# A change to a kernel

A Trainium2 kernel in raw Bass. Each change is traced through the code before it is run; then its result is given, and at the end why.

## The inputs

From the reference program:

~~~python
kernel_name = 'mk_prb_d2_jaxref_r8_62faa0'
~~~

The reference program's inputs, by name, type and shape:

~~~text
L0_attn_encoding: float32 [4, 1024, 128]
L0_attn_R: float32 [128, 128]
L0_ffn_gate_w: float32 [16, 128]
L0_ffn_w_gate: float32 [16, 128, 64]
L0_ffn_w_up: float32 [16, 128, 64]
L0_ffn_w_down: float32 [16, 64, 128]
L0_ffn_ws_gate: float32 [128, 64]
L0_ffn_ws_up: float32 [128, 64]
L0_ffn_ws_down: float32 [64, 128]
L1_attn_w_q: float32 [128, 128]
L1_attn_s_q: float32 []
L1_attn_b_q: float32 [128]
L1_attn_w_k: float32 [128, 128]
L1_attn_s_k: float32 []
L1_attn_b_k: float32 [128]
L1_attn_w_v: float32 [128, 128]
L1_attn_s_v: float32 []
L1_attn_b_v: float32 [128]
L1_attn_w_o: float32 [128, 128]
L1_attn_s_o: float32 []
L1_attn_b_o: float32 [128]
L1_ffn_g1: float32 [128]
L1_ffn_g2: float32 [128]
L1_ffn_w_down: float32 [128, 64]
L1_ffn_wq: float32 [64, 64]
L1_ffn_wk: float32 [64, 64]
L1_ffn_wv: float32 [64, 64]
L1_ffn_w_up: float32 [64, 128]
L1_ffn_router_w: float32 [128, 8]
L1_ffn_w1: float32 [8, 128, 256]
L1_ffn_w2: float32 [8, 256, 128]
L1_ffn_w3: float32 [8, 128, 256]
~~~

## The kernel

This version passes the check below. Parts that the changes do not touch are left out, as marked.

~~~python
from contextlib import ExitStack
import numpy as np
import concourse.bass as bass
from concourse import mybir
F32 = mybir.dt.float32
BF16 = mybir.dt.bfloat16
ALU = mybir.AluOpType
ACT = mybir.ActivationFunctionType
AX_X = mybir.AxisListType.X
P = 128
B, S, D = 4, 1024, 128
T = S // P
HALF = 512
HEADS = 16
PARTS = 3
HD = 8
HF = HD + 1
HDC = 4
# ... lines 19 to 22 left out
GROUPS = HEADS // GH
GR = GH * PARTS * HF
# ... lines 25 to 27 left out
MR = GH * PARTS
E0, M0 = 16, 64
E1, M1 = 8, 256
L = 64
C0 = (E0 + 1) * M0 // P + 1
# ... lines 33 to 72 left out
class Steps:
    def __init__(self, eng, sem, base):
        self.eng, self.sem, self.base, self.n = eng, sem, base, 0
    def done(self, ins):
        ins.then_inc(self.sem, 1)
        self.n += 1
    def wait(self):
        self.eng.wait_ge(self.sem, self.base + self.n)
def build(nc, h):
    with ExitStack() as ctx:
        def sb(name, cols, dt=F32):
            return ctx.enter_context(nc.sbuf_tensor(name, [P, cols], dt))
        def sem(name):
            return ctx.enter_context(nc.semaphore(name))
# ... lines 87 to 97 left out
        ident_f = const_f[:, 0:P]
# ... lines 99 to 121 left out
        x_b = sb("x_b", S)
        xn = sb("xn", S)
        xnT = sb("xnT", S)
        x1 = sb("x1", S)
        res = sb("res", S)
        qkv = sb("qkv", 3 * S)
# ... lines 128 to 134 left out
        stats = sb("stats", T * 6)
# ... lines 136 to 144 left out
        nmax0 = sb("nmax0", T)
# ... lines 146 to 148 left out
        slot = lambda n: buf[:, n * S:(n + 1) * S]
        p0 = [slot(0), slot(1)]
        pT0 = slot(2)
        encR = slot(3)
        sg = [slot(4)[:, 0:HALF], slot(4)[:, HALF:]]
        gu = [slot(5)[:, 0:HALF], slot(5)[:, HALF:]]
        hid = [slot(6)[:, 0:HALF], slot(6)[:, HALF:]]
        yT = slot(7)
        routeT = kT[:, 0:S]
        tT = qT[:, 0:2 * S].bitcast(F32)
        rest = slot(0)
        small = slot(1)[:, 0:6 * T * E0]
        spin_a, spin_b = slot(1), slot(2)
        cT, qk_c, turned = slot(3), slot(4), slot(5)
        q_turn = slot(6)[0:GR, 0:HALF].bitcast(BF16)
        k_turn = slot(6)[0:GR, HALF:].bitcast(BF16)
# ... lines 165 to 171 stand in the diff
        mT = k_tok[:, 0:HALF].bitcast(BF16)
        v_c = k_tok[:, HALF:]
        q_parts_c, k_parts_c = x_b[:].bitcast(BF16), xnT[:].bitcast(BF16)
# ... lines 175 to 185 left out
        def splits(kind):
            hd = (HD, HDC)[kind]
            sources = (heads4(q_tok), heads4(k_tok)) if kind == 0 else (turned4[:, :, 0:HEADS, :], turned4[:, :, HEADS:, :])
            left = [ap[:, 0:HEADS * T * hd].rearrange("p (t n d) -> p t n d", t=T, d=hd) for ap in (rest, k_rest)]
            parts = [lambda part, to=to: to[:, :, part, 0:hd].rearrange("p (t n) d -> p t n d", t=T)
                     for to in ((qp, kp), (qpc, kpc))[kind]]
            return list(zip(sources, left, parts))
        ps = [ctx.enter_context(nc.psum_tensor(f"ps{n}", [P, S], F32)) for n in range(4)]
        names = """first_in weights_in x_in out_stored setup_done var0_ready std0_ready var_ready std_ready
# ... lines 195 to 201 stand in the diff
        s = {n: sem(n) for n in names}
        block = ctx.enter_context(nc.Block())
# ... lines 204 to 210 stand in the diff
        FRONT = LOGITS + 1
        ROUTES = 5
        AHEAD = 10
        FRONT_PS = 3
        Y_BANK, SPREAD_BANK, LOGIT_BANK = 4, 5, 2
        def front_stages(step):
            count = FRONT + ROUTES - AHEAD
            return [AHEAD + k for k in range(count) if k * 2 * C1 // count == step]
        QKV_C_BANKS = (2, 3, 6, 7)
        PIECES = [[(j, t, half, lo, min(lo + HALF, (t + 1) * P if causal else S))
                   for j in range(GH) for t in range(T) for half, lo in enumerate(range(0, (t + 1) * P if causal else S, HALF))]
                  for causal in (False, True)]
        UNITS = [[(kc, j, max(kc * P, half * HALF) if causal else half * HALF, (half + 1) * HALF)
                  for kc in range(T) for j in range(GH) for half in range(2) if not (causal and kc * P >= (half + 1) * HALF)]
                 for causal in (False, True)]
        NP, NU = [len(p) for p in PIECES], [len(u) for u in UNITS]
# ... lines 227 to 243 left out
        TURNS = 2 * GH + 1
        def plan(kind, g):
# ... lines 246 to 249 left out
            first, last = (kind, g) == (0, 0), (kind, g) == (1, GROUPS - 1)
            after = kind if g < GROUPS - 1 else 1
            pieces = [] if last else [("piece", i) for i in range(NP[after])]
            end = [("values", 0), ("values", 1), ("outputs", 0), ("outputs", 1)] if not first else []
# ... lines 254 to 272 left out
        def _(sp):
            loads = [(const_b[:], h["const_b"]), (const_f[:], h["const_f"]), (R_w[:], h["R"]), (gate0[:], h["gate0"]),
                     (wg0[:], h["wg0"]), (wu0[:], h["wu0"]), (wd0[:, 0:(C0 - 1) * D], h["wd0a"]), (wd0[0:M0, (C0 - 1) * D:], h["wd0b"]),
                     (wqkv[:], h["wqkv"]), (wo[:], h["wo"]), (scale4[:], h["scale4"].partition_broadcast(P)),
                     (bias4[:], h["bias4"].partition_broadcast(P)), (g1[:], h["g1"]), (g2[:], h["g2"].partition_broadcast(P)),
                     (w_down[:], h["w_down"]), (wqkv1[0:L, :], h["wqkv1"]), (w_up[0:L, :], h["w_up"]), (router[:], h["router"]),
                     (wg1[:], h["wg1"]), (wu1[:], h["wu1"]), (wd1[:], h["wd1"])]
            x_view = h["x"].rearrange("b (t p) d -> b p t d", p=P)
            out_view = h["out"].rearrange("b (t p) d -> b p t d", p=P)
            sp.dma_start(x_b[:].rearrange("p (t d) -> p t d", d=D), x_view[0]).then_inc(s["x_in"], 16)
            assert len(loads) == N_FIRST + N_WEIGHTS
# ... lines 284 to 290 stand in the diff
                for kind, features in enumerate((HF, HFC)):
                    a = 2 * b + kind
                    with sp.Fori(0, GROUPS) as g:
                        sp.wait_ge(s["mt_ready"], a * GROUPS + g + 1)
                        for j in range(GH):
                            rows = slice(features - 1, features + 2 * PARTS * features, PARTS * features)
                            sp.dma_start(qT[rows, bass.ds((g * GH + j) * S, S)], mT[j * PARTS:(j + 1) * PARTS, :]).then_inc(s["m_rows"], 16)
            with sp.Fori(0, B - 1) as b:
                max_rows(b)
                sp.wait_ge(s["qc_psum"], (b + 1) * GROUPS * TURNS)
                sp.dma_start(x_b[:].rearrange("p (t d) -> p t d", d=D),
# ... lines 302 to 305 left out
            sp.wait_ge(s["out_stored"], 16 * B + 16)
        @block.gpsimd
        def _(pool):
            with pool.Fori(0, B) as b:
                for kind, (ready, values, hd) in enumerate(((1, v_tok, HD), (2, v_c, HDC))):
                    a = 2 * b + kind
                    with pool.Fori(0, GROUPS) as g:
                        pool.wait_ge(s["left_done"], (2 * b + ready) * 2 * (PARTS - 1))
                        pool.wait_ge(s["pv_done"], CREDIT + (a * GROUPS + g) * T)
                        pool.tensor_copy(v_st[:, :, :, 0:hd], values.rearrange("p (t n) -> p t n", t=T)
                                         [:, :, bass.ds(g * GH * hd, GH * hd)].rearrange("p t (j c) -> p t j c", c=hd)).then_inc(s["v_staged"], 1)
        @block.vector
        def _(dve):
            dve.memset(v_ones[:], 0.0).then_inc(s["max_done"], CREDIT)
# ... lines 320 to 326 stand in the diff
            dve.wait_ge(s["pv_done"], CREDIT)
            dve.memset(rt[:, :, 0, E0:E0 + 1], 1.0).then_inc(s["setup_done"], 1)
            dve.memset(v_st[:, :, :, HD:HF], 1.0).then_inc(s["setup_done"], 1)
# ... lines 330 to 338 stand in the diff
                st.done(dve.tensor_tensor(apart, even, odd, ALU.subtract))
                st.done(dve.tensor_tensor(variances, field[:, :, 2], field[:, :, 5], ALU.add))
                st.wait()
                st.done(dve.tensor_scalar(means, means, 0.5, None, ALU.mult))
                st.done(dve.scalar_tensor_tensor(apart, apart, 0.25, apart, ALU.mult, ALU.mult))
                st.wait()
                st.done(dve.scalar_tensor_tensor(variances, variances, 1.0 / D, apart, ALU.mult, ALU.add))
                st.wait()
            field = stats[:].rearrange("p (t k) -> p t k", k=6)
            means, variances, apart = (mv[:, n * T:(n + 1) * T] for n in range(3))
            def inverse_deviation(st, root_done, count, dst=rstd):
# ... lines 350 to 363 stand in the diff
                eq, key, hot1, left = view(2), view(3), view(4), view(5)
                col = lambda k: tops[:, k * T:(k + 1) * T]
                wide = lambda c: c.unsqueeze(2).to_broadcast([P, T, experts])
                order = rev.unsqueeze(1).to_broadcast([P, T, experts])
                def best(src, value):
                    st.done(dve.tensor_reduce(value, src, AX_X, ALU.max))
                    st.wait()
                    st.done(dve.tensor_tensor(eq, src, wide(value), ALU.is_equal))
                    st.wait()
                    st.done(dve.tensor_tensor(key, eq, order, ALU.mult))
                def first_of_equals(hot):
                    st.done(dve.tensor_reduce(col(4), key, AX_X, ALU.max))
                    st.wait()
                    st.done(dve.tensor_tensor(hot, key, wide(col(4)), ALU.is_equal))
                for step in steps:
                    st.wait()
                    if step == 0:
                        best(score, col(2))
                    elif step == 1:
                        first_of_equals(hot1)
                        st.wait()
                        st.done(dve.scalar_tensor_tensor(left, hot1, -4.0, score, ALU.mult, ALU.add))
                    elif step == 2:
                        best(left, col(3))
                    elif step == 3:
                        first_of_equals(eq)
                        st.wait()
                        st.done(dve.tensor_tensor(hot1, hot1, eq, ALU.add))
                        st.done(dve.scalar_tensor_tensor(col(5), col(2), eps, col(3), ALU.add, ALU.add))
                        st.wait()
                        st.done(dve.tensor_tensor(key, hot1, score, ALU.mult))
                        st.done(dve.reciprocal(col(6), col(5)))
                    else:
                        st.done(dve.scalar_tensor_tensor(left, key, scale, wide(col(6)), ALU.mult, ALU.mult))
                        st.wait()
                        for part in range(PARTS):
                            dst = rt[:, :, part, 0:experts]
                            ins = dve.tensor_copy(dst, left)
                            if part == PARTS - 1:
                                ins.then_inc(s["route_ready"], 1)
                                break
                            st.done(ins)
# ... lines 406 to 412 stand in the diff
                    m = hid_rows(n % chunks)
                    dve.wait_ge(s["sg_ready"], k + 1)
                    dve.tensor_tensor(gu[n % 2][0:m, :], sg[n % 2][0:m, :], ps[n % 2][0:m, HALF:], ALU.mult).then_inc(s["gu_ready"], 1)
                    if base + n >= 2:
                        dve.wait_ge(s["down_done"], k - 1)
# ... lines 418 to 423 stand in the diff
                        else:
                            front_routes(beside, stage - FRONT, route_steps)
            def front(b, stage):
                t, part = divmod(stage - TILES, 3)
# ... lines 428 to 434 stand in the diff
                    normalise(x_b, xn0, "x_norm_ready")
                elif TILES <= stage < LOGITS and part == 0:
                    dve.wait_ge(s["s0_psum"], b * T + t + 1)
                    dve.tensor_reduce(nmax0[:, t:t + 1], ps[FRONT_PS][:, 0:(t + 1) * P], AX_X, ALU.max, negate=True).then_inc(s["max0_ready"], 1)
                elif TILES <= stage < LOGITS and part == 2:
                    dve.wait_ge(s["p0_ready"], b * T + t + 1)
                    st.done(dve.reciprocal(rsum[:, t:t + 1], sum0[:, t:t + 1]))
                    st.wait()
                    dve.wait_ge(s["o0_psum"], b * T + t + 1)
                    dve.scalar_tensor_tensor(x0[:, t * D:(t + 1) * D], ps[FRONT_PS][:, 0:D], rsum[:, t:t + 1],
                                             x_b[:, t * D:(t + 1) * D], ALU.mult, ALU.add).then_inc(s["o0_used"], 1)
            LN_STEPS = 14
            def front_routes(b, step, st):
                e0, score = small[:, 0:T * E0], small[:, T * E0:2 * T * E0]
                if step == 0:
                    dve.wait_ge(s["e_ready"], 2 * b + 1)
                    st.done(dve.tensor_scalar(e0, e0, 1.0, None, ALU.add))
                    st.wait()
# ... lines 453 to 458 left out
            def batch(b, last):
                st = Steps(dve, s["dve_steps"], b * DVE_STEPS)
                def left_of(kind, part):
                    n = 2 * b + kind
                    for u, (src, left, parts) in enumerate(splits(kind)):
                        dve.wait_ge(s["part_done"], 2 * (PARTS * n + part) + u + 1)
                        if part:
                            dve.wait_ge(s["left_done"], 2 * ((PARTS - 1) * n + part - 1) + u + 1)
                        dve.tensor_tensor(left, left if part else src, parts(part), ALU.subtract).then_inc(s["left_done"], 1)
                def piece(kind, g, i):
                    j, t, half, lo, hi = PIECES[kind][i]
# ... lines 470 to 473 left out
                def maxima(kind, g):
                    G = (2 * b + kind) * GROUPS + g
                    ms = Steps(dve, s["m_steps"], G * M_STEPS)
                    dve.wait_ge(s["max_done"], CREDIT + pieces_before(b, kind, g) + NP[kind])
# ... lines 478 to 480 left out
                    ms.wait()
                    ms.done(dve.tensor_copy(mp[:, :, :, 0], m))
                    ms.wait()
                    ms.done(dve.tensor_tensor(r, m, mp[:, :, :, 0], ALU.subtract))
                    ms.wait()
                    ms.done(dve.tensor_copy(mp[:, :, :, 1], r))
                    ms.wait()
                    ms.done(dve.tensor_tensor(r, r, mp[:, :, :, 1], ALU.subtract))
                    ms.wait()
# ... lines 490 to 493 left out
                def stack_keys(g, m):
                    dve.wait_ge(s["kc_psum"], (b * GROUPS + g) * TURNS + m + 1)
                    if m == 0:
                        dst, src = k_turn_c, side_bank(g, "k", m)[0:GR, :].bitcast(BF16)
                    else:
                        at = g * GH * S + (m - 1) * HALF
                        dst, src = kT[:, at:at + HALF], side_bank(g, "k", m)
                    dve.tensor_scalar(dst, src, 1.0, None, ALU.mult).then_inc(s["kc_ready"], 1)
                def beside(kind, g, step):
# ... lines 503 to 513 left out
                def attentions(following):
# ... lines 515 to 519 left out
                    beside(0, 0, 0)
                    with dve.Fori(1, GROUPS - 1) as g:
                        beside(0, g, 1)
                    beside(0, GROUPS - 1, GROUPS - 1)
                    for g in range(GROUPS):
                        beside(1, g, g)
                    if following is not None:
# ... lines 527 to 529 left out
                def outputs(G, g, kind):
                    hd, dst = ((HD, heads_out), (HDC, heads_c))[kind]
                    dve.wait_ge(s["ot_psum"], G + 1)
                    o = bank(SIDE_BANK)[:, 0:T * OC].rearrange("p (t j c) -> p t j c", j=GH, c=HF)
                    inv = rsum_g[:].rearrange("p (t j) -> p t j", j=GH)
                    dve.reciprocal(inv, o[:, :, :, HD]).then_inc(s["rsum_done"], 1)
# ... lines 536 to 547 stand in the diff
                st.wait()
                st.done(dve.tensor_tensor(var[:], var[:], variances, ALU.mult))
                st.wait()
                dve.tensor_scalar(var[:], var[:], EPS, None, ALU.add).then_inc(s["var_ready"], 1)
                st.done(dve.memset(qp[:, :, :, HD:HF], 0.0))
                for t in range(T):
                    dve.wait_ge(s["qkv_psum"], T * b + t + 1)
                    for n, dst in enumerate((q_tok, k_tok, v_tok)):
                        ins = dve.scalar_tensor_tensor(dst[:, t * D:(t + 1) * D], bank(t % 2)[:, n * D:(n + 1) * D], scale4[:, n:n + 1],
                                                       bias4[:, n * D:(n + 1) * D], ALU.mult, ALU.add)
                    ins.then_inc(s["qkv_used"], 1)
                dve.wait_ge(s["qkv_used"], T * b + T)
# ... lines 560 to 562 left out
                dve.wait_ge(s["qkv_c_psum"], b + 1)
# ... lines 564 to 568 left out
                for t in range(T):
                    src = bank(QKV_C_BANKS[t // 2])[:, t % 2 * 3 * L:(t % 2 + 1) * 3 * L]
                    st.done(dve.tensor_scalar(qk_c[:, t * 2 * L:(t + 1) * 2 * L], src[:, 0:2 * L], rstd_c[:, t:t + 1], None, ALU.mult))
                    st.done(dve.tensor_scalar(v_c[:, t * L:(t + 1) * L], src[:, 2 * L:3 * L], rstd_c[:, t:t + 1], None, ALU.mult))
                st.wait()
# ... lines 574 to 578 left out
                for out_half, (first, second, op) in enumerate(((cos, sin, ALU.subtract), (sin, cos, ALU.add))):
                    st.done(dve.tensor_tensor(left4, pairs[:, :, :, :, 0], over(first), ALU.mult))
                    st.done(dve.tensor_tensor(right4, pairs[:, :, :, :, 1], over(second), ALU.mult))
                    st.wait()
                    ins = dve.tensor_tensor(turned_pairs[:, :, :, :, out_half], left4, right4, op)
                    if out_half == 0:
                        st.done(ins)
                        st.wait()
                ins.then_inc(s["turned_ready"], 1)
# ... lines 588 to 592 left out
                st.done(dve.tensor_tensor(res[:], xn[:], ps[1][:], ALU.add))
                if not last:
                    front(b + 1, 6)
                st.wait()
                statistics(st, res)
                st.done(dve.tensor_tensor(var[:], means, means, ALU.mult))
                st.wait()
                dve.scalar_tensor_tensor(var[:], var[:], EPS, variances, ALU.add, ALU.add).then_inc(s["var_ready"], 1)
                if not last:
                    front(b + 1, 7)
                inverse_deviation(st, "std_ready", 3 * b + 3)
# ... lines 604 to 610 stand in the diff
                st.wait()
                st.done(dve.tensor_tensor(x1[:], x1[:], res[:], ALU.add))
                z = small[:, 0:T * E1].rearrange("p (t e) -> p t e", e=E1)
                prob = small[:, T * E0:T * E0 + T * E1].rearrange("p (t e) -> p t e", e=E1)
# ... lines 615 to 618 left out
                st.wait()
                dve.tensor_tensor(z, logits, wide1(tops[:, 0:T]), ALU.subtract).then_inc(s["shift1_ready"], 1)
                dve.wait_ge(s["e_ready"], 2 * b + 2)
                st.done(dve.tensor_reduce(tops[:, T:2 * T], z, AX_X, ALU.add))
                st.wait()
                st.done(dve.reciprocal(tops[:, 0:T], tops[:, T:2 * T]))
                st.wait()
                st.done(dve.tensor_tensor(prob, z, wide1(tops[:, 0:T]), ALU.mult))
                st.wait()
                top2(st, prob, E1, rev1, 1.0, 0.0)
# ... lines 629 to 636 stand in the diff
            route_steps = steps_of_routes(0)
            for step in range(ROUTES):
                front_routes(0, step, route_steps)
            dve.wait_ge(s["weights_in"], 16 * N_WEIGHTS)
# ... lines 641 to 645 left out
        def _(act):
            act.wait_ge(s["first_in"], 16 * N_FIRST)
            def root(b, n):
# ... lines 649 to 656 stand in the diff
                if stage == 1:
# ... lines 658 to 665 stand in the diff
                elif stage == LOGITS:
                    act.wait_ge(s["logit_psum"], 2 * b + 1)
                    act.activation(small[:, 0:T * E0], ps[FRONT_PS][:, 0:T * E0], ACT.Exp, scale=-1.0).then_inc(s["e_ready"], 1)
                elif stage >= TILES and part == 0:
                    act.wait_ge(s["max0_ready"], b * T + t + 1)
                    act.activation(p0[t % 2][:, 0:keys], ps[FRONT_PS][:, 0:keys], ACT.Exp, bias=nmax0[:, t:t + 1],
                                   accum_out=sum0[:, t:t + 1]).then_inc(s["p0_ready"], 1)
                elif stage >= TILES and part == 1:
                    act.wait_ge(s["pt_psum"], b * T + t + 1)
                    act.activation(pT0[:, 0:keys], ps[FRONT_PS][:, 0:keys], ACT.Copy).then_inc(s["pt_ready"], 1)
            def mixture(b, which, base, chunks, hid_rows, beside=None):
                for n in range(2 * chunks):
                    m = hid_rows(n % chunks)
                    act.wait_ge(s["gu_psum"], STEPS * b + base + n + 1)
                    act.activation(sg[n % 2][0:m, :], ps[n % 2][0:m, 0:HALF], ACT.Silu).then_inc(s["sg_ready"], 1)
                    if n == 0:
                        routes_out(b, which)
                    if n == chunks:
                        leave(b, which, 0)
                    for stage in front_stages(n) if beside is not None else ():
                        if stage < FRONT:
                            front(beside, stage)
                leave(b, which, 1)
            def leave(b, which, half):
                act.wait_ge(s["down_done"], STEPS * b + (half + 1) * (C0, C1)[which] + (0, 2 * C0)[which])
                act.activation(yT[:, half * HALF:(half + 1) * HALF], bank(Y_BANK), ACT.Copy).then_inc(s["y_ready"], 1)
            def routes_out(b, n):
                act.wait_ge(s["rt_psum"], 2 * b + n + 1)
                act.activation(routeT[0:PARTS * CW, :], bank(SPREAD_BANK)[0:PARTS * CW, :].bitcast(BF16), ACT.Copy).then_inc(s["rt_ready"], 1)
            def batch(b, last):
                def part_of(kind, part):
                    n = 2 * b + kind
                    if part == 0:
                        act.wait_ge(s[("qkv_used", "turned_ready")[kind]], (b + 1) * (T, 1)[kind])
                    for u, (src, left, parts) in enumerate(splits(kind)):
                        if part:
                            act.wait_ge(s["left_done"], 2 * ((PARTS - 1) * n + part - 1) + u + 1)
                        act.activation(parts(part), left if part else src, ACT.Copy).then_inc(s["part_done"], 1)
                def stacks(g):
                    for n in range(2 + 2 * GH):
                        act.wait_ge(s["stack_psum"], (b * GROUPS + g) * (2 + 2 * GH) + n + 1)
                        src = ps[n % 2 * 2]
                        if n < 2:
                            act.activation((q_turn, k_turn)[n], src[0:GR, 0:HALF].bitcast(BF16), ACT.Copy).then_inc(s["stack_ready"], 1)
                        else:
                            act.activation((qT, kT)[n % 2][:, bass.ds((g * GH + n // 2 - 1) * S, S)], src[:],
                                           ACT.Copy).then_inc(s["stack_ready"], 1)
                def stack_queries(g, m):
                    act.wait_ge(s["qc_psum"], (b * GROUPS + g) * TURNS + m + 1)
                    if m == 0:
                        dst, src = q_turn_c, side_bank(g, "q", m)[0:GR, :].bitcast(BF16)
                    else:
                        at = g * GH * S + (m - 1) * HALF
                        dst, src = qT[:, at:at + HALF], side_bank(g, "q", m)
                    act.activation(dst, src, ACT.Copy).then_inc(s["qc_ready"], 1)
                def outputs(G):
                    act.wait_ge(s["pv_done"], CREDIT + (G + 1) * T)
                    act.activation(o_sb[:], ps[2][:], ACT.Copy).then_inc(s["o_evac"], 1)
                def group(kind, g, step):
                    G = (2 * b + kind) * GROUPS + g
                    first = (b * GROUPS + g) * NU[kind]
                    todo = plan(kind, step)
                    banks = banks_of_units(kind, step == GROUPS - 1)
                    for i, (kc, j, lo, hi) in enumerate(UNITS[kind]):
# ... lines 730 to 734 left out
                        act.wait_ge(s[ST_PSUM[kind]], first + i + 1)
                        if (kind, step, i) == (1, GROUPS - 1, NU[1] // 3) and not last:
                            front(b + 1, 1)
                        if j == 0:
                            act.wait_ge(s["pv_done"], CREDIT + G * T + kc - 1)
# ... lines 740 to 754 left out
                act.wait_ge(s["ct_psum"], b + 1)
                act.activation(cT[0:L, :], ps[2][0:L, :], ACT.Copy).then_inc(s["ct_ready"], 1)
# ... lines 757 to 767 left out
                evacuate(b, 2, heads_cT, L)
# ... lines 769 to 779 left out
                mixture(b, 1, 2 * C0, C1, lambda c: P, None if last else b + 1)
# ... lines 781 to 783 left out
                batch(b, False)
            batch(B - 1, True)
        @block.tensor
# ... lines 787 to 806 stand in the diff
                    pe.wait_ge(s["o0_used"], b * T + T)
                    for tile in range(T):
                        ins = pe.matmul(to[:, tile * E0:(tile + 1) * E0], xnT[:, tile * P:(tile + 1) * P], gate0[:], start=True, stop=True)
                    ins.then_inc(s["logit_psum"], 1)
                elif stage >= TILES and part == 0:
                    if t == 0:
                        pe.wait_ge(s["encr_ready"], b + 1)
                    else:
                        pe.wait_ge(s["o0_used"], b * T + t)
                    for lo in range(0, keys, HALF):
                        hi = min(keys, lo + HALF)
                        pe.matmul(to[:, lo:hi], encR[:, t * P:(t + 1) * P], xnT[:, lo:hi], start=True, stop=True)
                    pe.matmul(to[:, t * P:keys], ident_b, mask_q, start=False, stop=True, skip_group_check=True).then_inc(s["s0_psum"], 1)
                elif stage >= TILES and part == 1:
                    pe.wait_ge(s["p0_ready"], b * T + t + 1)
                    for j in range(t + 1):
                        ins = pe.transpose(to[:, j * P:(j + 1) * P], p0[t % 2][:, j * P:(j + 1) * P], ident_f)
                    ins.then_inc(s["pt_psum"], 1)
                elif stage >= TILES:
                    pe.wait_ge(s["pt_ready"], b * T + t + 1)
                    for j in range(t + 1):
                        ins = pe.matmul(to[:, 0:D], pT0[:, j * P:(j + 1) * P], xn0[:, j * D:(j + 1) * D], start=j == 0, stop=j == t)
                    ins.then_inc(s["o0_psum"], 1)
            def routes_in(b, n):
                pe.wait_ge(s["route_ready"], 2 * b + n + 1)
                dst = bank(SPREAD_BANK).bitcast(BF16)
                for t in range(T):
                    ins = pe.transpose(dst[0:PARTS * CW, t * P:(t + 1) * P], routes[:, t * PARTS * CW:(t + 1) * PARTS * CW], ident_b)
                ins.then_inc(s["rt_psum"], 1)
                pe.wait_ge(s["rt_ready"], 2 * b + n + 1)
            def mixture(b, which, base, chunks, hid_rows, wg, wu, wd, spread, xT, beside=None):
                def down(n):
                    half, c = n // chunks, n % chunks
                    m = hid_rows(c)
                    if c == 0 and half == 1:
                        pe.wait_ge(s["y_ready"], 4 * b + 2 * which + 1)
# ... lines 843 to 854 stand in the diff
                        routes_in(b, which)
                    for stage in front_stages(n) if beside is not None else ():
                        if stage < FRONT:
                            front(beside, stage)
# ... lines 859 to 869 stand in the diff
                        at = (t * GROUPS + g) * rows
                        ins = pe.transpose(dst[0:GR, t * P:(t + 1) * P], parts[:, at:at + GR], ident_b)
                    return ins
                def stacks(g, n):
                    pe.wait_ge(s["stack_ready"], (b * GROUPS + g) * (2 + 2 * GH) + n - 1 + CREDIT)
                    dst = ps[n % 2 * 2]
                    if n < 2:
                        ins = turn_parts((q_parts, k_parts)[n], g, GR, dst[:, 0:HALF].bitcast(BF16))
                    else:
                        j = n // 2 - 1
                        for half in range(2):
                            ins = pe.matmul(dst[:, half * HALF:(half + 1) * HALF], (pick_q, pick_k)[n % 2][0:GR, j * P:(j + 1) * P],
                                            (q_turn, k_turn)[n % 2][:, half * HALF:(half + 1) * HALF], start=True, stop=True)
                    ins.then_inc(s["stack_psum"], 1)
                def stacks_c(g, m, side):
                    count = (b * GROUPS + g) * TURNS + m
                    late = 1 if g == 0 and m >= 2 else 0
                    if side == "q":
                        if m >= 1 or g >= 1:
                            pe.wait_ge(s["qc_ready"], count - late)
                        if g >= 1:
                            pe.wait_ge(s["kc_ready"], count + CREDIT)
                        parts, pick, turned_parts, done = q_parts_c, pick_qc, q_turn_c, "qc_psum"
                    else:
                        if g >= 1:
                            pe.wait_ge(s["qc_ready"], count + 1)
                        else:
                            pe.wait_ge(s["kc_ready"], count - late + CREDIT)
# ... lines 898 to 900 left out
                    else:
                        j, half = (m - 1) // 2, (m - 1) % 2
# ... lines 903 to 907 left out
                def piece(kind, g, i):
                    j, t, half, lo, hi = PIECES[kind][i]
                    n = hi - lo
                    dst, gone = piece_bank(kind, g, i)
                    if i >= gone and not (kind == 0 and i == EARLY):
                        pe.wait_ge(s["max_done"], CREDIT + pieces_before(b, kind, g) + i - gone + 1)
# ... lines 914 to 917 left out
                def maxima(kind, g):
                    pe.wait_ge(s["m_split"], (2 * b + kind) * GROUPS + g + 1)
                    dst = piece_bank(kind, g, NP[kind])[0][0:MR, :].bitcast(BF16)
# ... lines 921 to 923 left out
                def scores(kind, g, i, banks):
                    kc, j, lo, hi = UNITS[kind][i]
                    dst = bank(banks[i % len(banks)])
# ... lines 927 to 945 left out
                def outputs(G, half):
                    if half == 0:
                        pe.wait_ge(s["norm_done"], CREDIT + G)
# ... lines 949 to 953 left out
                def group(kind, g, step):
# ... lines 955 to 959 left out
                    for i in range(NU[kind] + 1):
                        if i == 1:
                            pe.wait_ge(s["m_rows"], 16 * GH * (G + 1))
                            if (kind, step) == (0, GROUPS - 1):
                                pe.wait_ge(s["qc_ready"], b * GROUPS * TURNS + TURNS)
                                pe.wait_ge(s["kc_ready"], b * GROUPS * TURNS + TURNS + CREDIT)
# ... lines 966 to 970 left out
                        for what, *how in todo[i]:
# ... lines 972 to 975 left out
                            elif what == "stack":
                                if how[1:] == [0, "q"] and how[0] > 0:
                                    pe.wait_ge(s["norm_done"], CREDIT + G)
# ... lines 979 to 981 left out
                            elif what == "piece":
                                if how[0] == 0:
                                    pe.wait_ge(s["mt_ready"], G + 1)
                                if how[0] == 0 and after == 1:
                                    pe.wait_ge(s["qc_ready"], (b * GROUPS + later + 1) * TURNS)
                                    pe.wait_ge(s["kc_ready"], (b * GROUPS + later + 1) * TURNS + CREDIT)
                                if how[0] == EARLY and after == 0 and step > 0:
                                    pe.wait_ge(s["norm_done"], CREDIT + G)
# ... lines 990 to 992 left out
                def attentions():
                    pe.wait_ge(s["part_done"], 2 * PARTS * (2 * b + 1))
# ... lines 995 to 997 left out
                    pe.wait_ge(s["stack_ready"], CREDIT + b * GROUPS * each + each)
                    pe.wait_ge(s["turned_ready"], b + 1)
# ... lines 1000 to 1006 left out
                    pe.wait_ge(s["stack_ready"], CREDIT + (b + 1) * GROUPS * each)
                    pe.wait_ge(s["part_done"], 2 * PARTS * (2 * b + 2))
# ... lines 1009 to 1012 left out
                    for g in range(GROUPS):
                        group(1, g, g)
                    values(1, GROUPS - 1, T - 1, 0)
# ... lines 1016 to 1025 stand in the diff
                    if t == 1:
                        for half in range(2):
                            ins = pe.matmul(ps[2][0:L, half * HALF:(half + 1) * HALF], w_down[:], xnT[:, half * HALF:(half + 1) * HALF],
                                            start=True, stop=True)
                        ins.then_inc(s["ct_psum"], 1)
                pe.wait_ge(s["ct_ready"], b + 1)
                for t in range(T):
                    ins = pe.matmul(bank(QKV_C_BANKS[t // 2])[:, t % 2 * 3 * L:(t % 2 + 1) * 3 * L], cT[0:L, t * P:(t + 1) * P], wqkv1[0:L, :],
                                    start=True, stop=True)
                ins.then_inc(s["qkv_c_psum"], 1)
                attentions()
                turn(heads_out)
                if not last:
# ... lines 1039 to 1046 stand in the diff
                    front(b + 1, 3)
                pe.wait_ge(s["norm_done"], CREDIT + (2 * b + 2) * GROUPS)
# ... lines 1049 to 1067 stand in the diff
                    front(b + 1, 9)
                mixture(b, 1, 2 * C0, C1, lambda c: P, wg1, wu1, wd1, lambda c, m: sel1[0:PARTS * CW, (c // 2) * P:(c // 2) * P + m], tT,
                        None if last else b + 1)
            for stage in range(FRONT):
# ... lines 1072 to 1077 left out
def kernel(**inputs):
# ... lines 1079 to 1084 left out
    rows = lambda w: w.reshape(-1, P, D).transpose(1, 0, 2).reshape(P, -1)
# ... lines 1086 to 1109 left out
~~~

## The check

Each version is built for the chip and then run in the instruction-level simulator with its race detector on. The run must end, and the outputs must be finite and agree with the reference within bounds. A version can fail by a data race, a semaphore race, a deadlock, NaN or inf, wrong values, a read of memory that it has not written, or a refusal by the build. The simulator fills memory that was never written with NaN and refuses most reads of bytes that still belong to an earlier tile. The race detector takes semaphore waits and drains, with what follows from them, as order. Queue order serves between TensorE's matmuls and transposes, except in the row-tile case below; on another engine it does not order a compute instruction's write after an earlier compute instruction's read, whatever the distance. It also counts as data races, when nothing orders them, two engines on one PSUM bank and 32-partition quadrant, reads included; two matmuls from different row tiles of one tiling mode into one bank and quadrant; and two Pool instructions in which different Q7 cores both read or both write the same 16 partitions, the cores being counted from each operand's start partition. A wait on an engine's compute instruction covers its earlier compute instructions. Most reads of SBUF or PSUM bytes last written under another tensor's name are refused, padding included.

## Change 1, to the kernel above

~~~diff
--- before.py
+++ after.py
@@ -165,7 +165,7 @@
         q_tok, k_tok, v_tok = (qkv[:, n * S:(n + 1) * S] for n in range(3))
         heads_out, heads_outT = q_tok, k_tok
         heads_c = v_tok[:, 0:T * L]
-        heads_cT = v_tok[0:L, :]
+        heads_cT = slot(5)[0:L, :]
         xn0 = qT[:, 2 * S:4 * S].bitcast(F32)
         x0 = kT[:, 2 * S:4 * S].bitcast(F32)
         k_rest = slot(7)
@@ -195,7 +195,7 @@
         x_norm_ready xT_psum xT_ready tok_ready tokT_psum tokT_ready
         encr_psum encr_ready s0_psum max0_ready p0_ready pt_psum pt_ready o0_psum o0_used
         logit_psum shift1_ready e_ready route_ready rt_psum rt_ready gu_psum spread_psum sg_ready gu_ready hid_ready down_done
-        y_ready ytok_psum x1_ready qkv_psum qkv_used ct_psum ct_ready qkv_c_psum turned_ready part_done left_done
+        y_ready ytok_psum out_ready qkv_psum qkv_used ct_psum ct_ready qkv_c_psum turned_ready part_done left_done
         stack_psum stack_ready qc_psum qc_ready kc_psum kc_ready
         s_psum max_done m_steps m_split mt_psum mt_ready m_rows st_psum st_psum_causal p_ready p_ready_causal pv_done o_evac ot_psum
         norm_done v_staged proj_psum dve_steps front_steps rsum_done""".split()
@@ -204,7 +204,7 @@
         N_FIRST = 4
         N_WEIGHTS = 17
         CREDIT = 2
-        DVE_STEPS = 89
+        DVE_STEPS = 91
         FRONT_STEPS = 45
         M_STEPS = 5
         TURN_X, ENCODE, TILES, LOGITS = 2, 3, 4, 4 + 3 * T
@@ -284,7 +284,7 @@
             for n, (dst, src) in enumerate(loads):
                 sp.dma_start(dst, src).then_inc(s["first_in" if n < N_FIRST else "weights_in"], 16)
             def store(b):
-                sp.wait_ge(s["x1_ready"], CREDIT + 2 * b + 2)
+                sp.wait_ge(s["out_ready"], CREDIT + b + 1)
                 sp.dma_start(out_view[bass.ds(b, 1)].rearrange("b p t d -> (b p) t d"),
                              res[:].rearrange("p (t d) -> p t d", d=D)).then_inc(s["out_stored"], 16)
             def max_rows(b):
@@ -320,7 +320,7 @@
             dve.memset(routes[:], 0.0).then_inc(s["pv_done"], CREDIT)
             dve.memset(kp[:, :, 1:, HD:HF], 0.0).then_inc(s["norm_done"], CREDIT)
             dve.memset(kp[:, :, 0, HD:HF], 1.0).then_inc(s["kc_ready"], CREDIT)
-            dve.memset(nmax0[:], 0.0).then_inc(s["x1_ready"], CREDIT)
+            dve.memset(nmax0[:], 0.0).then_inc(s["out_ready"], CREDIT)
             dve.memset(tops[:, 0:T], 0.0).then_inc(s["out_stored"], 16)
             dve.memset(tops[:, T:], 0.0).then_inc(s["stack_ready"], CREDIT)
             dve.wait_ge(s["max_done"], CREDIT)
@@ -330,9 +330,14 @@
             dve.wait_ge(s["first_in"], 16 * N_FIRST)
             def tiles(ap):
                 return ap.rearrange("p (t c) -> p t c", t=T)
+            def half_statistics(st, src, half):
+                for t in range(half * T // 2, (half + 1) * T // 2):
+                    st.done(dve.bn_stats(stats[:, 6 * t:6 * t + 6], src[:, t * D:(t + 1) * D]))
             def statistics(st, src):
-                for t in range(T):
-                    st.done(dve.bn_stats(stats[:, 6 * t:6 * t + 6], src[:, t * D:(t + 1) * D]))
+                half_statistics(st, src, 0)
+                half_statistics(st, src, 1)
+                join_statistics(st)
+            def join_statistics(st):
                 st.wait()
                 even, odd = field[:, :, 1], field[:, :, 4]
                 st.done(dve.tensor_tensor(means, even, odd, ALU.add))
@@ -350,14 +355,15 @@
                 dve.wait_ge(s[root_done], count)
                 st.done(dve.reciprocal(dst[:], var[:]))
                 st.wait()
-            def variance(st, src, done):
-                statistics(st, src)
+            def variance(st, done):
+                join_statistics(st)
                 dve.tensor_scalar(var[:], variances, EPS, None, ALU.add).then_inc(s[done], 1)
             def normalise(src, dst, done):
                 for t in range(T):
                     ins = dve.tensor_scalar(dst[:, t * D:(t + 1) * D], src[:, t * D:(t + 1) * D], means[:, t:t + 1],
                                             rstd[:, t:t + 1], ALU.subtract, ALU.mult)
-                ins.then_inc(s[done], 1)
+                    if t % (T // 2) == T // 2 - 1:
+                        ins.then_inc(s[done], 1)
             def top2(st, score, experts, rev, scale, eps, steps=range(ROUTES)):
                 n = T * experts
                 view = lambda k: small[:, k * T * E0:k * T * E0 + n].rearrange("p (t e) -> p t e", e=experts)
@@ -406,7 +412,7 @@
                             st.wait()
                             st.done(dve.tensor_tensor(left, left, dst, ALU.subtract))
                             st.wait()
-            def mixture(b, base, chunks, hid_rows, beside=None):
+            def mixture(b, base, chunks, hid_rows, beside=None, first_half=None):
                 route_steps = steps_of_routes(beside) if beside is not None else None
                 for n in range(2 * chunks):
                     k = STEPS * b + base + n
@@ -418,6 +424,8 @@
                     dve.wait_ge(s["gu_ready"], k + 1)
                     dve.wait_ge(s["spread_psum"], k + 1)
                     dve.tensor_tensor(hid[n % 2][0:m, :], gu[n % 2][0:m, :], bank(SPREAD_BANK)[0:m, :], ALU.mult).then_inc(s["hid_ready"], 1)
+                    if first_half is not None and n == chunks + 2:
+                        first_half()
                     for stage in front_stages(n) if beside is not None else ():
                         if stage < FRONT:
                             front(beside, stage)
@@ -428,7 +436,9 @@
                 st = Steps(dve, s["front_steps"], b * FRONT_STEPS + (0 if stage == 0 else LN_STEPS if stage == 1 else LN_STEPS + 1 + max(t, 0)))
                 if stage == 0:
                     dve.wait_ge(s["x_in"], 16 * b + 16)
-                    variance(st, x_b, "var0_ready")
+                    half_statistics(st, x_b, 0)
+                    half_statistics(st, x_b, 1)
+                    variance(st, "var0_ready")
                     assert st.n == LN_STEPS, st.n
                 elif stage == 1:
                     inverse_deviation(st, "std0_ready", b + 1)
@@ -536,12 +546,16 @@
                     dve.wait_ge(s["rsum_done"], G + 1)
                     dst = tiles(dst)[:, :, bass.ds(g * GH * hd, GH * hd)].rearrange("p t (j d) -> p t j d", d=hd)
                     dve.tensor_tensor(dst, o[:, :, :, 0:hd], inv.unsqueeze(3).to_broadcast([P, T, GH, hd]), ALU.mult).then_inc(s["norm_done"], 1)
-                mixture(b, 0, C0, lambda c: P if c < C0 - 1 else M0)
-                dve.wait_ge(s["ytok_psum"], 2 * b + 1)
-                dve.wait_ge(s["o0_used"], b * T + T)
-                dve.tensor_tensor(x1[:], x0, ps[1][:], ALU.add).then_inc(s["x1_ready"], 1)
-                dve.wait_ge(s["x1_ready"], CREDIT + 2 * b + 1)
-                variance(st, x1, "var_ready")
+                def residual0(half):
+                    tok = slice(half * HALF, (half + 1) * HALF)
+                    dve.wait_ge(s["ytok_psum"], 3 * b + half + 1)
+                    dve.wait_ge(s["o0_used"], b * T + T)
+                    st.done(dve.tensor_tensor(x1[:, tok], x0[:, tok], ps[FRONT_PS][:, tok], ALU.add))
+                    st.wait()
+                    half_statistics(st, x1, half)
+                mixture(b, 0, C0, lambda c: P if c < C0 - 1 else M0, first_half=lambda: residual0(0))
+                residual0(1)
+                variance(st, "var_ready")
                 inverse_deviation(st, "std_ready", 3 * b + 1)
                 normalise(x1, xn, "tok_ready")
                 st.done(dve.tensor_tensor(var[:], rstd[:], rstd[:], ALU.mult))
@@ -604,7 +618,8 @@
                 for t in range(T):
                     ins = dve.scalar_tensor_tensor(q_tok[:, t * D:(t + 1) * D], res[:, t * D:(t + 1) * D], rstd[:, t:t + 1], g2[:],
                                                    ALU.mult, ALU.mult)
-                ins.then_inc(s["tok_ready"], 1)
+                    if t % (T // 2) == T // 2 - 1:
+                        ins.then_inc(s["tok_ready"], 1)
                 st.done(dve.scalar_tensor_tensor(x1[:], ps[2][:], scale4[:, 3:4], x1[:], ALU.mult, ALU.add))
                 st.wait()
                 st.done(dve.tensor_tensor(tiles(x1[:]), tiles(x1[:]), bias4[:, 3 * D:4 * D].unsqueeze(1).to_broadcast([P, T, D]), ALU.add))
@@ -629,8 +644,8 @@
                 if not last:
                     front(b + 1, 9)
                 mixture(b, 2 * C0, C1, lambda c: P, None if last else b + 1)
-                dve.wait_ge(s["ytok_psum"], 2 * b + 2)
-                dve.tensor_tensor(res[:], x1[:], ps[1][:], ALU.add).then_inc(s["x1_ready"], 1)
+                dve.wait_ge(s["ytok_psum"], 3 * b + 3)
+                dve.tensor_tensor(res[:], x1[:], ps[1][:], ALU.add).then_inc(s["out_ready"], 1)
                 assert st.n == DVE_STEPS, st.n
             for stage in range(LOGITS):
                 front(0, stage)
@@ -649,8 +664,10 @@
                 act.wait_ge(s["var_ready"], 3 * b + n + 1)
                 act.activation(var[:], var[:], ACT.Sqrt).then_inc(s["std_ready"], 1)
             def evacuate(b, n, dst, rows=P):
-                act.wait_ge(s["tokT_psum"], 4 * b + n + 1)
-                act.activation(dst[0:rows, :], ps[0][0:rows, :], ACT.Copy).then_inc(s["tokT_ready"], 1)
+                for half in range(2):
+                    tok = slice(half * HALF, (half + 1) * HALF)
+                    act.wait_ge(s["tokT_psum"], 8 * b + 2 * n + half + 1)
+                    act.activation(dst[0:rows, tok], ps[0][0:rows, tok], ACT.Copy).then_inc(s["tokT_ready"], 1)
             def front(b, stage):
                 t, part = divmod(stage - TILES, 3)
                 keys = (t + 1) * P
@@ -658,8 +675,10 @@
                     act.wait_ge(s["var0_ready"], b + 1)
                     act.activation(var[:], var[:], ACT.Sqrt).then_inc(s["std0_ready"], 1)
                 elif stage == TURN_X:
-                    act.wait_ge(s["xT_psum"], b + 1)
-                    act.activation(xnT[:], ps[FRONT_PS][:], ACT.Copy).then_inc(s["xT_ready"], 1)
+                    for half in range(2):
+                        tok = slice(half * HALF, (half + 1) * HALF)
+                        act.wait_ge(s["xT_psum"], 2 * b + half + 1)
+                        act.activation(xnT[:, tok], ps[FRONT_PS][:, tok], ACT.Copy).then_inc(s["xT_ready"], 1)
                 elif stage == ENCODE:
                     act.wait_ge(s["encr_psum"], b + 1)
                     act.activation(encR, ps[FRONT_PS][:], ACT.Copy).then_inc(s["encr_ready"], 1)
@@ -787,20 +806,22 @@
         def _(pe):
             pe.wait_ge(s["first_in"], 16 * N_FIRST)
             pe.wait_ge(s["setup_done"], 2)
-            def turn(src, width=D, dst=ps[0], done="tokT_psum"):
+            def turn(src, width=D, dst=ps[0], done="tokT_psum", ready=None, count=0):
                 for t in range(T):
+                    if ready is not None and t % (T // 2) == 0:
+                        pe.wait_ge(s[ready], count + t * 2 // T + 1)
                     to, tile = dst[0:width, t * P:(t + 1) * P], src[:, t * width:(t + 1) * width]
                     ins = pe.transpose(to, tile, ident_f) if width == D else pe.matmul(to, tile, ident_f, start=True, stop=True)
-                ins.then_inc(s[done], 1)
+                    if t % (T // 2) == T // 2 - 1:
+                        ins.then_inc(s[done], 1)
             def front(b, stage):
                 t, part = divmod(stage - TILES, 3)
                 to, keys = ps[FRONT_PS], (t + 1) * P
                 if stage == TURN_X:
-                    pe.wait_ge(s["x_norm_ready"], b + 1)
-                    turn(xn0, D, to, "xT_psum")
+                    turn(xn0, D, to, "xT_psum", "x_norm_ready", 2 * b)
                 elif stage == ENCODE:
-                    pe.wait_ge(s["xT_ready"], b + 1)
                     for half in range(2):
+                        pe.wait_ge(s["xT_ready"], 2 * b + half + 1)
                         ins = pe.matmul(to[:, half * HALF:(half + 1) * HALF], R_w[:], xnT[:, half * HALF:(half + 1) * HALF], start=True, stop=True)
                     ins.then_inc(s["encr_psum"], 1)
                 elif stage == LOGITS:
@@ -843,12 +864,17 @@
                     pe.wait_ge(s["hid_ready"], STEPS * b + base + n + 1)
                     pe.matmul(bank(Y_BANK), wd[0:m, c * D:(c + 1) * D], hid[n % 2][0:m, :],
                               start=c == 0, stop=c == chunks - 1).then_inc(s["down_done"], 1)
+                def back(first, end):
+                    pe.wait_ge(s["y_ready"], 4 * b + 2 * which + end * 2 // T)
+                    for t in range(first, end):
+                        ins = pe.transpose(ps[(FRONT_PS, 1)[which]][:, t * P:(t + 1) * P], yT[:, t * P:(t + 1) * P], ident_f)
+                    ins.then_inc(s["ytok_psum"], 1)
                 for n in range(2 * chunks):
                     half, c = n // chunks, n % chunks
                     m = hid_rows(c)
                     tok = slice(half * HALF, (half + 1) * HALF)
                     if n == 1 and which == 0:
-                        pe.wait_ge(s["x1_ready"], CREDIT + 2 * b)
+                        pe.wait_ge(s["out_ready"], CREDIT + b)
                     pe.matmul(ps[n % 2][0:m, 0:HALF], wg[:, c * P:c * P + m], xT[:, tok], start=True, stop=True)
                     pe.matmul(ps[n % 2][0:m, HALF:], wu[:, c * P:c * P + m], xT[:, tok], start=True, stop=True).then_inc(s["gu_psum"], 1)
                     if n == 0:
@@ -859,11 +885,10 @@
                     if n >= 1:
                         down(n - 1)
                     pe.matmul(bank(SPREAD_BANK)[0:m, :], spread(c, m), routeT[0:PARTS * CW, tok], start=True, stop=True).then_inc(s["spread_psum"], 1)
+                    if which == 0 and n == chunks + 1:
+                        back(0, T // 2)
                 down(2 * chunks - 1)
-                pe.wait_ge(s["y_ready"], 4 * b + 2 * which + 2)
-                for t in range(T):
-                    ins = pe.transpose(ps[1][:, t * P:(t + 1) * P], yT[:, t * P:(t + 1) * P], ident_f)
-                ins.then_inc(s["ytok_psum"], 1)
+                back(T // 2 if which == 0 else 0, T)
             def batch(b, last):
                 def turn_parts(parts, g, rows, dst):
                     for t in range(T):
@@ -1016,10 +1041,13 @@
                     values(1, GROUPS - 1, T - 1, 1)
                 mixture(b, 0, 0, C0, lambda c: P if c < C0 - 1 else M0, wg0, wu0, wd0,
                         lambda c, m: sel0[0:PARTS * CW, c * P:c * P + m], xnT)
-                pe.wait_ge(s["tok_ready"], 2 * b + 1)
-                turn(xn)
-                pe.wait_ge(s["tokT_ready"], 4 * b + 1)
+                def turned_tile(n, t):
+                    if t % (T // 2) == 0:
+                        pe.wait_ge(s["tokT_ready"], 8 * b + 2 * n + t * 2 // T + 1)
+                turn(xn, ready="tok_ready", count=4 * b)
                 for t in range(T):
+                    if t < 2:
+                        pe.wait_ge(s["tokT_ready"], 8 * b + t + 1)
                     if t >= 2:
                         pe.wait_ge(s["qkv_used"], T * b + t - 1)
                     pe.matmul(bank(t % 2)[:, 0:3 * D], xnT[:, t * P:(t + 1) * P], wqkv[:], start=True, stop=True).then_inc(s["qkv_psum"], 1)
@@ -1039,8 +1067,8 @@
                     front(b + 1, 2)
                 outputs((2 * b + 2) * GROUPS - 1, 0)
                 outputs((2 * b + 2) * GROUPS - 1, 1)
-                pe.wait_ge(s["tokT_ready"], 4 * b + 2)
                 for t in range(T):
+                    turned_tile(1, t)
                     ins = pe.matmul(ps[2][:, t * D:(t + 1) * D], heads_outT[:, t * P:(t + 1) * P], wo[:], start=True, stop=True)
                 ins.then_inc(s["proj_psum"], 1)
                 if not last:
@@ -1049,19 +1077,18 @@
                 turn(heads_c, L)
                 if not last:
                     front(b + 1, 4)
-                pe.wait_ge(s["tokT_ready"], 4 * b + 3)
                 for t in range(T):
+                    turned_tile(2, t)
                     ins = pe.matmul(ps[1][:, t * D:(t + 1) * D], heads_cT[:, t * P:(t + 1) * P], w_up[0:L, :], start=True, stop=True)
                 ins.then_inc(s["proj_psum"], 1)
                 if not last:
                     for stage in (5, 6, 7):
                         front(b + 1, stage)
-                pe.wait_ge(s["tok_ready"], 2 * b + 2)
-                turn(q_tok)
+                turn(q_tok, ready="tok_ready", count=4 * b + 2)
                 if not last:
                     front(b + 1, 8)
-                pe.wait_ge(s["tokT_ready"], 4 * b + 4)
                 for t in range(T):
+                    turned_tile(3, t)
                     ins = pe.matmul(bank(LOGIT_BANK)[:, t * E1:(t + 1) * E1], tT[:, t * P:(t + 1) * P], router[:], start=True, stop=True)
                 ins.then_inc(s["logit_psum"], 1)
                 if not last:
~~~

### Trace

1. Hunks in the diff's order.
- `heads_cT` moves from `v_tok[0:L, :]` to `slot(5)[0:L, :]`, shared with `turned` and `gu`.
- `x1_ready` is renamed `out_ready`. `DVE_STEPS` goes from 89 to 91.
- `store` waits on `out_ready` at `CREDIT + b + 1`; the `nmax0` memset gives its credit.
- `statistics` is split into halves and a join; `variance` only joins.
- `normalise` increments twice, so `x_norm_ready` rises by 2 per batch.
- DVE `mixture` takes `first_half`, called at `n == chunks + 2`.
- `residual0(half)` reads `ps[FRONT_PS]`, writes half of `x1`, and waits on `ytok_psum` at `3*b`.
- The `q_tok` scaling increments `tok_ready` twice; the last residual counts `3*b + 3`.
- ACT `evacuate` and TURN_X work by halves of 512 columns.
- PE `turn` increments per half and may wait per half; ENCODE waits per half.
- PE `back` transposes `yT` into `ps[3]` (which 0) or `ps[1]` (which 1).
- PE `turned_tile` and the QKV loop take finer waits.

2. Counts of `DVE_STEPS`. The old code sent the `x1` add to `x1_ready`, outside `st`. Now each `residual0` does `st.done(dve.tensor_tensor(x1[:, tok], ...))`, two per batch. The eight `bn_stats` stay eight and the join is unchanged. 89 + 2 = 91, so `assert st.n == DVE_STEPS` holds. Stage 0 of `front` still has eight `bn_stats` and the join, so `LN_STEPS` stays 14.

3. Counts of `ytok_psum`. Which 0 calls `back(0, 4)` and `back(4, 8)`; which 1 calls `back(0, 8)`: three per batch. DVE waits for 3b+1, 3b+2 and 3b+3 in that order. For b=0: 1, 2, 3; for b=3: 10, 11, 12. The counts agree.

4. `y_ready` in `back`: `4*b + 2*which + end*2//T`. Which 0 gives 4b+1 for end 4 and 4b+2 for end 8; which 1 gives 4b+4. ACT's `leave` adds one per half, four per batch. These match.

5. Does the early `back` deadlock? C0 = 17*64//128 + 1 = 9, so n runs 0..17. At PE n=10, `down(9)` has c == 0 and half == 1 and already waits for 4b+1, so `back` adds no new dependency. ACT's `leave` at n=9 waits for nine `down_done`; the ninth, `down(8)`, is issued at PE n=9 before the spread. DVE calls `residual0(0)` at n=11 after its `hid`, and waits for a `back` issued by PE at n=10. PE depends for that on `hid` up to 9 only. No cycle.

6. Who last read `ps[3]` (banks 6 and 7) before `back(0, 4)`? The LOGITS exponential on ACT reads it and raises `e_ready`. DVE `front_routes` step 0 waits for `2*b + 1` of it, its later steps raise `route_ready`, and PE `routes_in` waits for `2*b + 1` of that near n=0 of this mixture. So the read is complete. The attention output reads by DVE end in `o0_used`, awaited before the logits matmuls. Between the two `back` calls, DVE reads bank 6, and the second call writes bank 7: different banks. PE's mixture itself uses banks 0 to 3, 4 and 5. Next writers of 6 and 7 are the QKV_C matmuls, behind `tok_ready`, which DVE raises after both reads. Closed.

7. `residual0` and DVE's own hazards. The Trainium skill says of VectorE that a same-engine read-after-write needs a semaphore. `st.wait()` stands between the `x1` add and `half_statistics`, and that wait also covers older DVE reads of `stats`. The `x1` half is written after this batch's `wait_ge(s["gu_ready"], k + 1)`, which covers the previous batch's read of `x1`. `join_statistics` starts with `st.wait()`. No front work runs beside mixture 0, since `beside` is None there, so nothing intervenes in `st` or `stats`. The add has one PSUM input, which the engine allows.

8. `out_ready`. DVE raises it once per batch. PE at n=1 of mixture 0 waits for `CREDIT + b`: the earlier batch's final read of `ps[1]` is finished before `ps[1]` is overwritten. For b=0 the credit of 2 suffices. `store(b)` waits for b+1 results. The mixture-0 read no longer touches `ps[1]`, so losing its increment leaves no gap there.

9. `tok_ready` and `x_norm_ready`. Two per call, two calls per batch for `tok_ready`. `turn(xn, count=4*b)` waits 4b+1 at t=0 and 4b+2 at t=4; `turn(q_tok, count=4*b+2)` waits 4b+3 and 4b+4. TURN_X waits 2b+1 and 2b+2. Each half covers tiles 0..3 or 4..7, exactly what DVE finished.

10. `tokT_psum` and `tokT_ready`. Four turns of two halves: eight. `evacuate` waits for `8*b + 2*n + half + 1`; `turned_tile(n, t)` waits for the same values at t=0 and t=4. For n=3, b=3: 31 and 32, the last increments. The first half of `ps[0]` is bank 0 and the second is bank 1, so ACT reads bank 0 while PE writes bank 1. That is not a collision under the bank rule in the Trainium skill's PSUM page.

11. QKV loop: t=0 writes bank 0 after 8b+1 (ACT has left bank 0); t=1 writes bank 1 after 8b+2. At t=1 the `w_down` matmuls read both halves of `xnT`, both ready. Tiles 4..7 also come after 8b+2. Do later turns reuse `ps[0]` early? Each is preceded by `turned_tile(n, 4)`, which awaits the second half's evacuation. Closed.

12. Writing destinations early: does a half evacuated early overwrite a source still being transposed? n=0: `xn` to `xnT`. n=1: `q_tok` to `k_tok`; the `mT` and `v_c` views in `k_tok` were consumed through `m_rows` and the value staging before the last values matmuls. n=3: `q_tok` to `tT` in `qT`. n=2: the old `heads_cT` would share `v_tok` columns with `heads_c`; the new place is `slot(5)`, disjoint from it.

13. Is `slot(5)` free then? `turned` is read by ACT's part 0 and DVE's left step. PE waits for `part_done` of kind 1, covering ACT, and for `norm_done` at `CREDIT + (2*b + 2)*GROUPS` before `turn(heads_c, L)`, covering DVE. ACT's write waits on `tokT_psum` after that. Front stages use slots 0 to 3. The next writer is `gu` in mixture 1, behind `sg_ready`, ACT and PE's `gu_psum`, issued after the `w_up` matmuls; these finish in order on TensorE. Rows 0..63 are written before they are read. The alias lines in 175 to 185 are left out.

14. ENCODE: half 0 overwrites bank 6 after `xT_ready` 2b+1, when ACT has read that half; half 1 overwrites bank 7 after 2b+2. Each reads only its own half of `xnT`. The score matmuls come after both and after `encr_ready`.

15. Weighing. No fault was found in counts, banks or aliases. The riskiest new access is `back(0, T // 2)` writing bank 6 in the middle of mixture 0; the chain `e_ready` to `route_ready` to `routes_in` closes it. Next is ACT's write of `heads_cT` into `slot(5)`, closed by the `norm_done` and `part_done` waits. The remaining risk lies in lines left out. The forecast is a pass.

Verdict before the run: it passes the check (chance of passing: 91 in 100).

### Result

The version passed the check.

## Why change 1 passed

A near version failed with a data race:

~~~text
RaceCondition: Single-core race (core 0)
WRITE(qkv) without proper synchronization with prior op READ(qkv) which is PE instruction #2239, but this WRITE is only synchronized with PE instructions through #2238.
Prior Instruction I-14564 :  PE Matmult out=[dt.float32@ps0_set+512:[[1024, 64], [1, 128]]] in=[dt.float32@const_f_set:[[220, 128], [1, 128]], dt.float32@qkv_set+2304:[[3072, 128], [1, 64]]] start_tensor_calc=True stop_tensor_calc=True tile_size=(128, 64) tile_position=(0, 0) 
[cut]
~~~

From that version to this one:

~~~diff
--- before.py
+++ after.py
@@ -166,5 +166,5 @@
         heads_out, heads_outT = q_tok, k_tok
         heads_c = v_tok[:, 0:T * L]
-        heads_cT = v_tok[0:L, :]
+        heads_cT = slot(5)[0:L, :]
         xn0 = qT[:, 2 * S:4 * S].bitcast(F32)
         x0 = kT[:, 2 * S:4 * S].bitcast(F32)
~~~

The riskiest spot is the half-by-half turn of `heads_c`. `turn` now increments `tokT_psum` after tile 3. `evacuate` waits for `8*b + 2*n + half + 1`, so ACT may copy out half 0 while PE still transposes tiles 4 to 7.

The source is `heads_c = v_tok[:, 0:T * L]`, qkv columns 2048 to 2559. With `heads_cT = v_tok[0:L, :]`, half 0 of the copy would write those same 512 columns on partitions 0 to 63. The near version's message shows this. PE #2239 reads `qkv_set+2304`, which is 2048 + 4·64, and writes `ps0_set+512`: tile 4. The write is synchronized only through #2238, so tile 3. The writer is cut off, but the two versions differ only in `heads_cT`, and the one printed write through it is `evacuate(b, 2, heads_cT, L)`; its half 1 waits for tile 7, so the writer is ACT's half-0 copy.

`heads_cT = slot(5)[0:L, :]` removes the overlap. In the kernel before the change the same alias was safe because `turn` incremented once, after all eight tiles.

`slot(5)` is free of the readers of `turned`: PE waits for `part_done` at `2 * PARTS * (2 * b + 2)` and `norm_done` at `CREDIT + (2 * b + 2) * GROUPS` before this turn, which covers them. The next `gu` write follows the `w_up` matmuls through `gu_psum` and `sg_ready`.

The deciding rule, from the check's text and the message, is that a wait covers PE only up to the incrementing instruction.

On a chip. No chip run of this version is shown, and a pass in the simulator leaves that open.

The trace in hindsight. The forecast was right. Step 12 decided it, with "the old `heads_cT` would share `v_tok` columns with `heads_c`", and step 13 cleared `slot(5)`. The last step nevertheless ranked `back(0, T // 2)` above this.

Step 11 is false in "Each is preceded by `turned_tile(n, 4)`": `turn(heads_out)` follows the QKV loop, whose wait at t=1 is `8*b + 2`. That wait covers the evacuation of `turn(xn)`.

Step 12 took the destinations of turns 0, 1 and 3 from left-out `evacuate` calls; only `evacuate(b, 2, heads_cT, L)` is printed. Step 6's link from `e_ready` to `route_ready` passes partly through left-out lines. The pass settles both doubts for the simulator's check.

To carry over. When one completion signal is split into halves, check whether the consumer's early half writes over source columns that the producer's second half has yet to read.
